# A change to a kernel

A Trainium2 kernel in Tile. Each change is traced through the code before it is run; then its result is given, and at the end why.

## The inputs

The reference program's inputs, by name, type and shape:

~~~text
L0_attn_hidden_states: float32 [2, 1024, 512]
L0_attn_Wq: float32 [512, 1024]
L0_attn_Wk: float32 [512, 1024]
L0_attn_Wv: float32 [512, 2048]
L0_attn_Wg: float32 [512, 2048]
L0_attn_Ws: float32 [512, 1024]
L0_attn_Wo: float32 [2048, 512]
L0_attn_g_norm_weight: float32 [128]
L0_ffn_w_router: float32 [2, 512]
L0_ffn_w_fc: float32 [2, 2048, 512]
L0_ffn_w_proj: float32 [2, 512, 2048]
~~~

## The kernel

This version passes the check below. Parts that the changes do not touch are left out, as marked.

~~~python
from contextlib import ExitStack
import concourse.bass as bass
import concourse.tile as tile
from concourse.ap import dram_disjoint_views
from concourse import mybir
from concourse.bass import ts
from concourse.masks import make_identity
from concourse._compat import with_exitstack
F32 = mybir.dt.float32
AF = mybir.ActivationFunctionType
ALU = mybir.AluOpType
AX = mybir.AxisListType
P = 128
B, T, D = 2, 1024, 512
NT = B * T // P
NBLK = B * T // 512
DC = D // P
NE, HID = 2, 2048
HQ = 512
NHQ = HID // HQ
H, DK, DV, M = 16, 64, 128, 64
HG = 4
NG = H // HG
NPR = HG // 2
NC = T // P
EPS = 1e-5
NSLOT = 17 * P
# ... lines 28 to 35 stand in the diff
    ctx: ExitStack,
    tc: tile.TileContext,
    x_in: bass.AP,
    w_fc: bass.AP,
    w_proj: bass.AP,
    w_router: bass.AP,
    w_q: bass.AP,
    w_ks: bass.AP,
    w_v: bass.AP,
    w_g: bass.AP,
    w_o: bass.AP,
    g_norm: bass.AP,
    out: bass.AP,
):
    nc = tc.nc
    PSUM = bass.MemoryType.PSUM
    const = ctx.enter_context(tc.tile_pool(name="const", bufs=1))
    large = ctx.enter_context(tc.tile_pool(name="large", bufs=14))
    wpool = ctx.enter_context(tc.tile_pool(name="wq", bufs=2))
    work = ctx.enter_context(tc.tile_pool(name="work", bufs=2))
    small = ctx.enter_context(tc.tile_pool(name="small", bufs=3))
    ps2 = ctx.enter_context(tc.tile_pool(name="ps2", bufs=2, space=PSUM))
    ps1 = ctx.enter_context(tc.tile_pool(name="ps1", bufs=1, space=PSUM))
    def token_rows(ph):
        return [large_tile([P, 4, ROW], f"x{ph}_{blk}") for blk in range(NBLK)]
    def large_tile(shape, name):
# ... lines 62 to 73 stand in the diff
    nc.gpsimd.memset(ones, 1.0)
    causal = const.tile([P, NPR, P], F32, tag="causal", name="causal")
    for h in range(NPR):
        nc.gpsimd.affine_select(
            out=causal[:, h, :],
            in_=ones,
            pattern=[[1, P]],
            compare_op=ALU.is_ge,
            fill=0.0,
            base=0,
            channel_multiplier=-1,
# ... lines 85 to 90 stand in the diff
    nc.vector.tensor_tensor(
        wd, wrow[:, :, :, 0].rearrange("p q c -> p c q"),
        wrow[:, :, :, 1].rearrange("p q c -> p c q"), ALU.subtract,
    )
    wd = wd.rearrange("p c q -> p (c q)")
    toki = const.tile([P, NT], mybir.dt.int32, tag="toki", name="toki")
    nc.gpsimd.iota(toki, pattern=[[P, NT]], base=0, channel_multiplier=1)
    tokid = const.tile([P, NT], F32, tag="tokid", name="tokid")
    nc.gpsimd.tensor_copy(tokid, toki)
    tili = const.tile([P, NT], mybir.dt.int32, tag="tili", name="tili")
# ... lines 101 to 113 stand in the diff
    gn = const.tile([P, 1], F32, tag="gn", name="gn")
    nc.sync.dma_start(out=gn, in_=g_norm)
    gnh = const.tile([P, 1], F32, tag="gnh", name="gnh")
    nc.vector.tensor_scalar(gnh, gn, 0.5, None, ALU.mult)
    sk_st, sv_st = [], []
    for b in range(B):
        sk = const.tile([P, NPR, 2 * M], F32, tag=f"sk{b}", name=f"sk{b}")
        sv = const.tile([P, NPR, 2 * DV], F32, tag=f"sv{b}", name=f"sv{b}")
        nc.gpsimd.memset(sk, 0.0)
# ... lines 123 to 128 stand in the diff
    x1_views = dram_disjoint_views(x1, NSLOT // P)
    out_views = dram_disjoint_views(out.rearrange("n p d -> (n p) d"), NSLOT // P)
    def load_w(src, name):
# ... lines 132 to 155 stand in the diff
        return small.tile(shape, dt, tag=tag, name=name, bufs=bufs)
    def load_expert(src, e, ck, name):
        t = large_tile([P, src.shape[2]], name)
        nc.sync.dma_start(
            out=t, in_=src[bass.ds(e * NHQ + ck, 1), :, :].rearrange("o p f -> p (o f)")
# ... lines 161 to 169 stand in the diff
            self.before = small_t([P, NT], "bef", f"bef{ph}")
            self.pos = small_t([P, NT], "pos", f"pos{ph}", mybir.dt.int32)
            self.own = small_t([P, NPASS], "own", f"own{ph}")
            self.seen = self.ranked = self.done = 0
        def feed(self):
            V, i = nc.vector, self.seen
            nm = f"{self.ph}_{i}"
            row = self.rows[i // 4][:, i % 4, :]
            st = small.tile([P, 6], F32, tag="bnst", name=f"bnst{nm}")
            V.bn_stats(st, row[:, 0:D])
            V.bn_aggr(row[:, D : D + 2], st)
            prod = work.tile([P, D], F32, tag="prod", name=f"pr{nm}", bufs=1)
            V.scalar_tensor_tensor(
                prod, row[:, 0:D], row[:, D : D + 1], wd, ALU.subtract, ALU.mult,
                accum_out=row[:, D + 2 : D + 3],
            )
            self.seen += 1
# ... lines 187 to 196 stand in the diff
            g = slice(i0, i0 + n)
            rows = self.rows[i0 // 4][:, i0 % 4 : i0 % 4 + n, :]
            nm = f"{ph}_{i0}"
            V.tensor_scalar(e1[:, g].unsqueeze(2), rows[:, :, D + 2 : D + 3], 0.0, None, ALU.is_lt)
            V.tensor_tensor_scan(
                run[:, g], ones[:, 0:n], e1[:, g],
                run[:, i0 - 1 : i0] if i0 else 0.0, ALU.mult, ALU.add,
            )
            V.tensor_tensor(before[:, g], run[:, g], e1[:, g], ALU.subtract)
# ... lines 206 to 213 stand in the diff
            V.tensor_tensor(self.pos[:, g], r0, r1, ALU.add)
            rstd = rows[:, :, D + 1 : D + 2]
            nc.scalar.activation(rstd, rstd, AF.Sqrt, bias=eps)
            V.reciprocal(rstd, rstd)
            for i in range(i0, i0 + n):
                nc.gpsimd.indirect_dma_start(
                    out=xs_views[i][:, :],
                    out_offset=bass.IndirectOffsetOnAxis(ap=self.pos[:, i : i + 1], axis=0),
                    in_=rows[:, i - i0, :],
# ... lines 223 to 246 stand in the diff
            nc.sync.dma_start(
                out=raw,
                in_=xs[bass.ds(self.first[ps], n * P), :].rearrange("(j p) f -> p j f", p=P),
            )
# ... lines 251 to 258 stand in the diff
            k = small_t([P, 1], "k", f"k{ph}")
# ... lines 260 to 270 stand in the diff
            V.tensor_scalar(f0, own[:, 0:1], float(self.passes[0] * P), None, ALU.mult)
            for j in range(1, NPASS):
                start = float(self.starts[j] * P + REGION)
                V.tensor_scalar(f1, f0, -1.0, start, ALU.mult, ALU.add)
                V.scalar_tensor_tensor(f[:, j : j + 1], f0, 2.0, own[:, j : j + 1], ALU.mult, ALU.mult)
                V.scalar_tensor_tensor(
                    f[:, j : j + 1], own[:, j : j + 1], -start, f[:, j : j + 1], ALU.mult, ALU.add
                )
                V.tensor_tensor(f[:, j : j + 1], f[:, j : j + 1], f1, ALU.add)
                if j < NPASS - 1:
                    V.scalar_tensor_tensor(
                        f0, own[:, j : j + 1], float(self.passes[j] * P), f0, ALU.mult, ALU.add
                    )
            V.tensor_scalar(tab[:, 2 : 2 + NPASS], own, -1.0, 1.0, ALU.mult, ALU.add)
            V.tensor_copy(tab[:, 3 + NPASS :], f[:, 1:])
            ld = nc.sync.value_load
            for e in range(NE):
                end = ld(tab[0:1, e : e + 1], min_val=e * REGION, max_val=e * REGION + NT * P)
                for t in range(1 + e):
                    nc.sync.dma_start(
                        out=xs_views[NT + e][bass.ds(end + t * P, P), :], in_=blank
                    )
            for j in range(1, NPASS):
                self.first.append(ld(
                    tab[0:1, 2 + NPASS + j : 3 + NPASS + j],
# ... lines 296 to 305 stand in the diff
            nc.vector.tensor_tensor(
                d.unsqueeze(2), raw[:, :, D + 1 : D + 2], raw[:, :, D + 2 : D + 3], ALU.mult
            )
            nc.vector.scalar_tensor_tensor(mw, d, -1.0, d, ALU.mult, ALU.min)
# ... lines 310 to 315 stand in the diff
                nc.vector.tensor_scalar(
                    xn, raw[:, j, 0:D], raw[:, j, D : D + 1], raw[:, j, D + 1 : D + 2],
                    ALU.subtract, ALU.mult,
                )
                tp = ps1.tile([P, DC, P], F32, tag="tr", name=f"lt{ph}_{ps}_{j}")
# ... lines 321 to 327 stand in the diff
            nc.scalar.activation(r, h, AF.Relu, scale=0.5)
            t = work.tile([P, n], F32, tag="sq", name=f"t{nm}")
            nc.vector.scalar_tensor_tensor(t, h, 0.5, r, ALU.mult, ALU.add)
            at = work.tile([P, n], F32, tag=A_TAGS[hc], name=f"a{nm}", bufs=3)
            nc.scalar.activation(at, t, AF.Square)
            return at
        def hidden(ps, ck, xT, wfc, a):
            n = PASSES[ps] * P
            for hc in range(HQ // P):
                nm = f"{ph}_{ps}_{ck}_{hc}"
                hp = ps2.tile([P, n], F32, tag="pj", name=f"hp{nm}")
                for dc in range(DC):
                    nc.tensor.matmul(
                        hp,
                        lhsT=wfc[:, dc * HQ + hc * P : dc * HQ + (hc + 1) * P],
                        rhs=xT[:, dc, :],
                        start=(dc == 0), stop=(dc == DC - 1),
                    )
                a.append(activate(hp, hc, nm))
                yield
        def token_sums(ps, xT):
            lo, hi = slice(0, 256), slice(256, 512)
            T = large_tile([P, 4, 2, 256], f"T{ph}_{ps}")
            V = nc.vector
            V.tensor_tensor(T[:, 0], xT[:, 0:2, hi], xT[:, 0:2, lo], ALU.subtract)
            V.tensor_tensor(T[:, 1], xT[:, 2:4, hi], T[:, 0], ALU.subtract)
            V.tensor_tensor(T[:, 2], xT[:, 2:4, hi], xT[:, 0:2, hi], ALU.subtract)
            V.tensor_tensor(T[:, 3], xT[:, 2:4, lo], T[:, 1], ALU.subtract)
            return T
        def weight_sums(ps, ck, wfc):
            w = wfc.rearrange("p (k d h) -> p k d h", k=2, d=2)
            lo, hi = slice(0, 256), slice(256, 512)
            S = large_tile([P, 4, 2, 256], f"S{ph}_{ps}_{ck}")
            G = nc.gpsimd
            G.tensor_tensor(S[:, 0], w[:, 0, :, hi], w[:, 1, :, hi], ALU.add)
            G.tensor_tensor(S[:, 1], S[:, 0], w[:, 0, :, lo], ALU.subtract)
            G.tensor_tensor(S[:, 2], w[:, 0, :, lo], w[:, 0, :, hi], ALU.subtract)
            G.tensor_tensor(S[:, 3], w[:, 1, :, lo], S[:, 1], ALU.subtract)
            return S
        def hidden_fast(ps, ck, xT, T, wfc, S, a):
            w = wfc.rearrange("p (k d h) -> p k d h", k=2, d=2)
            lo, hi = slice(0, 256), slice(256, 512)
            a += [None] * 4
            for q in range(2):
                nm = f"{ph}_{ps}_{ck}_{q}"
                first, second = ts(q, P), slice(256 + q * P, 256 + (q + 1) * P)
                U = ps2.tile([P, 256], F32, tag="pj", name=f"hU{nm}")
                V = ps2.tile([P, 256], F32, tag="pj", name=f"hV{nm}")
                C = ps1.tile([P, 256], F32, tag="st", name=f"hC{nm}")
                def product(bank, left, right, start):
                    for d in range(2):
                        nc.tensor.matmul(
                            bank, lhsT=left[:, d, :], rhs=right[:, d, :],
                            start=start and d == 0, stop=d == 1, skip_group_check=True,
                        )
                def keep(name):
                    t = work.tile([P, 256], F32, tag=name, name=f"{name}{nm}")
                    nc.scalar.copy(t, U)
                    return t
                hA = work.tile([P, 512], F32, tag="oT", name=f"hA{nm}")
                hB = work.tile([P, 512], F32, tag="oT", name=f"hB{nm}")
                product(U, w[:, 0, :, first], xT[:, 0:2, lo], True)
                p1 = keep("rC")
                product(V, S[:, 0, :, first], T[:, 0], True)
                product(C, w[:, 1, :, first], xT[:, 2:4, lo], True)
                nc.vector.tensor_tensor(hA[:, lo], C, p1, ALU.add)
                yield
                product(U, S[:, 1, :, first], T[:, 1], False)
                u2 = keep("e")
                yield
                product(U, S[:, 2, :, first], T[:, 2], False)
                u3 = keep("uT")
                nc.vector.tensor_tensor(hB[:, hi], V, u3, ALU.add)
                yield
                product(U, w[:, 1, :, second], T[:, 3], False)
                nc.scalar.copy(hB[:, lo], U)
                a[q + 2] = activate(hB, q + 2, nm + "b")
                yield
                product(V, S[:, 3, :, first], xT[:, 2:4, hi], False)
                nc.vector.tensor_tensor(hA[:, hi], V, u2, ALU.add)
                a[q] = activate(hA, q, nm + "a")
        def project(ps, ck, a, wp, ops, raw, mw):
            for j in range(PASSES[ps]):
                if ck == 0:
                    pool, tag = OP_TAGS[j]
                    ops.append(pool.tile([P, D], F32, tag=tag, name=f"op{ph}_{ps}_{j}"))
                for hc in range(HQ // P):
                    nc.tensor.matmul(
                        ops[j], lhsT=a[hc][:, ts(j, P)], rhs=wp[:, ts(hc, D)],
                        start=(ck == 0 and hc == 0), stop=(ck == NHQ - 1 and hc == HQ // P - 1),
                    )
                    yield
                if ck == NHQ - 1:
                    y = raw[:, j, 0:D]
                    nc.vector.scalar_tensor_tensor(
# ... lines 423 to 434 stand in the diff
        for ps in range(NPASS):
# ... lines 436 to 489 stand in the diff
                nc.tensor.matmul(
                    pj, lhsT=xT[u.blk][:, dc, ts(u.c % 4, P)], rhs=w[:, ts(dc, 512)],
                    start=(dc == 0), stop=(dc == DC - 1),
                )
            return pj
        def keys_slots(u):
            pj = project_tokens(u, u.wks, "pks")
            u.k = work.tile([P, HG * DK], F32, tag="k", name=f"k{u.nm}")
            nc.scalar.copy(u.k, pj[:, 0 : HG * DK])
            u.E = work.tile([P, HG * M], F32, tag="E", name=f"E{u.nm}", bufs=3)
            nc.vector.tensor_scalar(u.E, pj[:, HG * DK :], -32.0, 32.0, ALU.max, ALU.min)
            nc.scalar.activation(u.E, u.E, AF.Exp)
        def values(u):
            pj = project_tokens(u, u.wv, "pv")
            u.v = work.tile([P, HG * DV], F32, tag="v", name=f"v{u.nm}", bufs=3)
            nc.scalar.copy(u.v, pj)
        def gates(u):
            pj = project_tokens(u, u.wg, "pg")
            th = work.tile([P, HG * DV], F32, tag="th", name=f"th{u.nm}")
            nc.scalar.activation(th, pj, AF.Tanh, scale=0.5)
            u.sg = work.tile([P, HG * DV], F32, tag="sg", name=f"sg{u.nm}", bufs=3)
            nc.vector.scalar_tensor_tensor(u.sg, th, 1.0, pj, ALU.add, ALU.mult)
        def queries(u, prev):
            if u.c % 4:
                u.qT = prev.qT
                return
            u.qT = work.tile([P, NPR, 512], F32, tag="qT", name=f"qT{u.nm}")
            for pr in range(NPR):
                pj = ps2.tile([P, 512], F32, tag="pj", name=f"pq{u.nm}_{pr}")
                for dc in range(DC):
                    c0 = dc * HG * DK + pr * P
                    nc.tensor.matmul(
                        pj, lhsT=u.wq[:, c0 : c0 + P], rhs=xT[u.blk][:, dc, :],
                        start=(dc == 0), stop=(dc == DC - 1),
                    )
                nc.scalar.mul(u.qT[:, pr, :], pj, DK ** -0.5)
        def transpose_keys_slots(u):
            tp = ps1.tile([P, 2 * NPR, P], F32, tag="tr", name=f"tk{u.nm}")
# ... lines 528 to 532 left out
        def masked_products(u, name, lT, rT):
            m = work.tile([P, HG, P], F32, tag="msk", name=f"{name}{u.nm}", bufs=3)
            for j in range(2):
                r = slice(j * 64, (j + 1) * 64)
                pp = ps2.tile([P, NPR, P], F32, tag="at", name=f"{name}p{u.nm}_{j}")
# ... lines 538 to 558 left out
            op = ps1.tile([P, NPR, P], F32, tag="ok", name=f"ok{u.nm}")
# ... lines 560 to 573 left out
        def slot_softmax(u):
            tp = ps1.tile([P, HG, M], F32, tag="st", name=f"ts{u.nm}")
# ... lines 576 to 587 left out
        def update_key_state(u):
            if u.c == NC - 1:
                return
            sp = ps1.tile([P, NPR, 2 * M], F32, tag="st", name=f"skp{u.nm}")
# ... lines 592 to 596 left out
            for j in range(2):
                r, m = slice(j * DK, (j + 1) * DK), ts(j, M)
                st = sk_st[u.b][r, :, m]
# ... lines 600 to 603 left out
        def transpose_u(u):
            tp = ps1.tile([P, NPR, P], F32, tag="tr", name=f"tu{u.nm}")
# ... lines 606 to 609 left out
            u.uT = work.tile([P, NPR, P], F32, tag="uT", name=f"uT{u.nm}")
# ... lines 611 to 613 left out
        def outputs(u):
# ... lines 615 to 627 left out
            sq = work.tile([P, HG, DV], F32, tag="sq", name=f"sq{u.nm}")
            nc.scalar.activation(sq, op, AF.Square)
            ms = small.tile([P, HG, 1], F32, tag="ms", name=f"ms{u.nm}")
            nc.vector.tensor_reduce(ms, sq, AX.X, ALU.add)
            nc.vector.tensor_tensor(ms, ms, u.rs, ALU.mult)
            nc.vector.tensor_tensor(ms, ms, u.rs, ALU.mult)
            nc.scalar.activation(ms, ms, AF.Sqrt, bias=eps, scale=1.0 / DV)
            nc.vector.reciprocal(ms, ms)
            nc.vector.tensor_tensor(ms, ms, u.rs, ALU.mult)
            sg = u.sg.rearrange("p (h v) -> p h v", h=HG)
            nc.gpsimd.tensor_tensor(sg, sg, ms.to_broadcast([P, HG, DV]), ALU.mult)
            u.og = work.tile([P, HG, DV], F32, tag="og", name=f"og{u.nm}")
            nc.vector.tensor_tensor(u.og, op, sg, ALU.mult)
        def update_value_state(u):
            if u.c == NC - 1:
                return
            sp = ps1.tile([P, NPR, DV], F32, tag="st", name=f"svp{u.nm}")
            for h in range(HG):
                j = h % 2
                nc.tensor.matmul(
                    sp[j * M : (j + 1) * M, h // 2, :],
                    lhsT=u.E[:, ts(h, M)], rhs=u.v[:, ts(h, DV)], start=True, stop=True,
                )
            for j in range(2):
                r, v = slice(j * M, (j + 1) * M), ts(j, DV)
                st = sv_st[u.b][r, :, v]
                if u.c == 0:
                    nc.vector.tensor_copy(st, sp[r, :, :])
                else:
                    nc.vector.tensor_tensor(st, sp[r, :, :], st, ALU.add)
        def transpose_out(u):
            tp = ps1.tile([P, HG, P], F32, tag="tr", name=f"to{u.nm}")
            for h in range(HG):
                nc.tensor.transpose(tp[:, h, :], u.og[:, h, :], ident)
            u.oT = work.tile([P, HG, P], F32, tag="oT", name=f"oT{u.nm}")
            nc.scalar.activation(u.oT, tp, AF.Copy, scale=gnh)
        def project_out(u):
            pj = ps2.tile([P, D], F32, tag="pj", name=f"po{u.nm}")
            for h in range(HG):
                nc.tensor.matmul(
                    pj, lhsT=u.oT[:, h, :], rhs=u.wo[:, ts(h, D)],
                    start=(h == 0), stop=(h == HG - 1),
                )
            x = rows[u.blk][:, u.c % 4, 0:D]
            nc.vector.tensor_tensor(x, pj, x, ALU.add)
# ... lines 673 to 680 stand in the diff
                    u.i = b * NC + c
                    u.blk = u.i // 4
# ... lines 683 to 728 stand in the diff
    from concourse.bass_utils import run_bass_kernel_spmd
    a = {k.removeprefix("L0_"): np.asarray(v) for k, v in inputs.items()}
    def columns(w, per):
        return w.reshape(DC, P, -1, per).transpose(2, 1, 0, 3)
    fc = a["ffn_w_fc"].reshape(NE, NHQ, HQ, DC, P).transpose(0, 1, 4, 3, 2)
    proj = a["ffn_w_proj"].reshape(NE, D, NHQ, HQ // P, P).transpose(0, 2, 4, 3, 1)
    ks = np.concatenate(
        [columns(a["attn_Wk"], HG * DK), columns(a["attn_Ws"], HG * M)], axis=3
    )
    laid = {
        "x": a["attn_hidden_states"].reshape(NT, P, D),
        "w_fc": fc.reshape(NE * NHQ, P, DC * HQ),
        "w_proj": proj.reshape(NE * NHQ, P, HQ // P * D),
        "w_router": a["ffn_w_router"].reshape(NE, DC, P).transpose(2, 1, 0).reshape(P, DC * NE),
        "w_q": columns(a["attn_Wq"], HG * DK).reshape(NG, P, -1),
        "w_ks": ks.reshape(NG, P, -1),
        "w_v": columns(a["attn_Wv"], HG * DV).reshape(NG, P, -1),
        "w_g": columns(a["attn_Wg"], HG * DV).reshape(NG, P, -1),
        "w_o": a["attn_Wo"].reshape(NG, HG, DV, D).transpose(0, 2, 1, 3).reshape(NG, P, -1),
        "g_norm": a["attn_g_norm_weight"].reshape(P, 1),
    }
    nc = bacc.Bacc("TRN2", target_bir_lowering=False, num_devices=1)
    arrays, args = {}, []
    for name, v in laid.items():
        v = np.ascontiguousarray(v)
        arrays[f"in_{name}_dram"] = v
        args.append(
            nc.dram_tensor(f"in_{name}_dram", v.shape, mybir.dt.from_np(v.dtype), kind="ExternalInput").ap()
        )
    args.append(nc.dram_tensor("out_0_dram", (NT, P, D), F32, kind="ExternalOutput").ap())
# ... lines 759 to 761 left out
    return r.results[0]["out_0_dram"].reshape(B, T, D)
~~~

## The check

Each version is built for the chip and then run in the instruction-level simulator with its race detector on. The run must end, and the outputs must be finite and agree with the reference within bounds. A version can fail by a data race, a semaphore race, a deadlock, NaN or inf, wrong values, a read of memory that it has not written, or a refusal by the build. The simulator fills memory that was never written with NaN and refuses most reads of bytes that still belong to an earlier tile. Tile gives a tile its slot at its first write; tiles of one tag take their slots in the order in which the code first writes them, while other ready work may be reordered; a deadlock over slots is found when the kernel is built. The race detector takes semaphore waits and drains, with what follows from them, as order. Queue order serves between TensorE's matmuls and transposes, except in the row-tile case below; on another engine it does not order a compute instruction's write after an earlier compute instruction's read, whatever the distance. It also counts as data races, when nothing orders them, two engines on one PSUM bank and 32-partition quadrant, reads included; two matmuls from different row tiles of one tiling mode into one bank and quadrant; and two Pool instructions in which different Q7 cores both read or both write the same 16 partitions, the cores being counted from each operand's start partition. A wait on an engine's compute instruction covers its earlier compute instructions. Most reads of SBUF or PSUM bytes last written under another tensor's name are refused, padding included.

## Change 1, to the kernel above

~~~diff
--- before.py
+++ after.py
@@ -28,8 +28,11 @@
 REGION = NSLOT + P
 ROW = D + 4
 NOTOK = 1 << 20
-FIRST = ((2, 4, 4, 4, 2, 1), (4, 4, 4, 2, 2), 1)
-LAST = ((4, 4, 4, 2, 2, 1), (4, 4, 4, 2, 1, 1), 2)
+def x1_block(blk):
+    return (blk + NBLK // 2) % NBLK
+NTB = T // P
+FIRST = ((2, 4, 2, 4, 1, 4), (4, 4, 4, 2, 2))
+LAST = ((4, 4, 4, 2, 2, 1), (4, 4, 4, 2, 1, 1))
 NPASS = 6
 @with_exitstack
 def tile_macaron(
@@ -62,12 +65,15 @@
         return large.tile(shape, F32, tag="big", name=name)
     rows = token_rows(0)
     wrow = wpool.tile([P, P, DC, NE], F32, tag="wq", name="wrow")
-    nc.scalar.dma_start(
-        out=wrow.rearrange("p q c e -> p (q c e)"),
-        in_=w_router.rearrange("q f -> (q f)").unsqueeze(0).to_broadcast([P, P * DC * NE]),
-    )
     for i in range(NT):
-        (nc.scalar if 0 < i < 4 else nc.sync).dma_start(out=rows[i // 4][:, i % 4, 0:D], in_=x_in[i])
+        (nc.scalar if i in (1, 3) else nc.sync).dma_start(
+            out=rows[i // 4][:, i % 4, 0:D], in_=x_in[i]
+        )
+        if i == 1:
+            nc.sync.dma_start(
+                out=wrow.rearrange("p q c e -> p (q c e)"),
+                in_=w_router.rearrange("q f -> (q f)").unsqueeze(0).to_broadcast([P, P * DC * NE]),
+            )
     ident = const.tile([P, P], F32, tag="ident", name="ident")
     make_identity(nc, ident)
     ones = const.tile([P, P], F32, tag="ones", name="ones")
@@ -85,6 +91,8 @@
         )
     eps = const.tile([P, 1], F32, tag="eps", name="eps")
     nc.gpsimd.memset(eps, EPS)
+    warm = const.tile([P, 1], F32, tag="warm", name="warm")
+    nc.scalar.activation(warm, eps, AF.Sqrt)
     strict = const.tile([P, P], F32, tag="strict", name="strict")
     nc.gpsimd.tensor_tensor(strict, causal[:, 0, :], ident, ALU.subtract)
     wd = const.tile([P, DC, P], F32, tag="wd", name="wd")
@@ -101,13 +109,13 @@
     nc.gpsimd.iota(tili, pattern=[[P, NT]], base=0, channel_multiplier=0)
     tile0 = const.tile([P, NT], F32, tag="tile0", name="tile0")
     nc.gpsimd.tensor_copy(tile0, tili)
-    def number_tokens(rows):
-        for blk in range(NBLK):
-            nc.gpsimd.tensor_copy(
-                rows[blk][:, :, ROW - 1 : ROW].bitcast(mybir.dt.int32),
-                toki[:, ts(blk, 4)].unsqueeze(2),
-            )
-    number_tokens(rows)
+    def number_tokens(rows, blk, to):
+        nc.gpsimd.tensor_copy(
+            rows[blk][:, :, ROW - 1 : ROW].bitcast(mybir.dt.int32),
+            toki[:, ts(to, 4)].unsqueeze(2),
+        )
+    for blk in range(NBLK):
+        number_tokens(rows, blk, x1_block(blk))
     blank = const.tile([P, ROW], F32, tag="blank", name="blank")
     nc.gpsimd.memset(blank[:, 0 : ROW - 1], 0.0)
     nc.gpsimd.memset(blank[:, ROW - 1 : ROW].bitcast(mybir.dt.int32), NOTOK)
@@ -123,6 +131,10 @@
         nc.gpsimd.memset(sv, 0.0)
         sk_st.append(sk)
         sv_st.append(sv)
+    sloti = work.tile([P, 2 * P], mybir.dt.int32, tag="e", name="sloti")
+    nc.gpsimd.iota(sloti, pattern=[[1, 2 * P]], base=0, channel_multiplier=0)
+    slot = work.tile([P, 2 * P], F32, tag="uT", name="slot")
+    nc.gpsimd.tensor_copy(slot, sloti)
     xs = tc.dram_tile([NE * REGION, ROW], F32, name="xs")
     xs_views = dram_disjoint_views(xs, NT + NE)
     x1 = tc.dram_tile([NT * P, D], F32, name="x1")
@@ -132,24 +144,26 @@
         t = large_tile([P, src.shape[1]], name)
         nc.sync.dma_start(out=t, in_=src)
         return t
-    def layernorm_T(x, blk, ph):
-        xT = large_tile([P, DC, 512], f"xnT{ph}_{blk}")
-        for j in range(4):
-            nm = f"{ph}_{blk}_{j}"
-            st = small.tile([P, 6], F32, tag="bnst", name=f"bnst{nm}")
-            nc.vector.bn_stats(st, x[:, j, 0:D])
-            mv = small.tile([P, 2], F32, tag="mv", name=f"mv{nm}")
-            nc.vector.bn_aggr(mv, st)
-            rstd = small.tile([P, 1], F32, tag="rstd", name=f"rstd{nm}")
-            nc.scalar.activation(rstd, mv[:, 1:2], AF.Sqrt, bias=eps)
-            nc.vector.reciprocal(rstd, rstd)
-            xn = work.tile([P, D], F32, tag="og", name=f"xn{nm}")
-            nc.vector.tensor_scalar(xn, x[:, j, 0:D], mv[:, 0:1], rstd, ALU.subtract, ALU.mult)
-            tp = ps1.tile([P, DC, P], F32, tag="tr", name=f"lt{nm}")
-            for dc in range(DC):
-                nc.tensor.transpose(tp[:, dc, :], xn[:, ts(dc, P)], ident)
-            nc.scalar.copy(xT[:, :, ts(j, P)], tp)
-        return xT
+    def layernorm_T(src, xT, b, ph):
+        for blk in range(2 * b, 2 * b + 2):
+            xT[blk] = large_tile([P, DC, 512], f"xnT{ph}_{blk}")
+            for j in range(4):
+                nm = f"{ph}_{blk}_{j}"
+                x = work.tile([P, D], F32, tag="xr", name=f"xr{nm}")
+                nc.sync.dma_start(out=x, in_=src[ts(x1_block(blk) * 4 + j, P), :])
+                st = small.tile([P, 6], F32, tag="bnst", name=f"bnst{nm}")
+                nc.vector.bn_stats(st, x)
+                mv = small.tile([P, 2], F32, tag="mv", name=f"mv{nm}")
+                nc.vector.bn_aggr(mv, st)
+                rstd = small.tile([P, 1], F32, tag="rstd", name=f"rstd{nm}")
+                nc.scalar.activation(rstd, mv[:, 1:2], AF.Sqrt, bias=eps)
+                nc.vector.reciprocal(rstd, rstd)
+                nc.vector.tensor_scalar(x, x, mv[:, 0:1], rstd, ALU.subtract, ALU.mult)
+                tp = ps1.tile([P, DC, P], F32, tag="tr", name=f"ln{nm}")
+                for dc in range(DC):
+                    nc.tensor.transpose(tp[:, dc, :], x[:, ts(dc, P)], ident)
+                nc.scalar.copy(xT[blk][:, :, ts(j, P)], tp)
+                yield
     A_TAGS = ("kET", "v", "sg", "msk")
     OP_TAGS = ((ps2, "at"), (ps2, "at"), (ps1, "ok"), (ps1, "ov"))
     def small_t(shape, tag, name, dt=F32, bufs=2):
@@ -161,9 +175,9 @@
         )
         return t
     class Mixture:
-        def __init__(self, ph, plan):
-            self.ph, self.rows = ph, None
-            self.passes, self.groups, self.lead = plan
+        def __init__(self, ph, plan, split):
+            self.ph, self.rows, self.split = ph, None, split
+            self.passes, self.groups = plan
             self.starts = [sum(self.passes[:j]) for j in range(NPASS)]
             self.e1 = small_t([P, NT], "e1", f"e1{ph}")
             self.run = small_t([P, NT], "run", f"run{ph}")
@@ -187,10 +201,6 @@
             if self.seen == self.ranked + self.groups[self.done]:
                 self.rank(self.groups[self.done])
                 self.done += 1
-                if self.done == self.lead:
-                    self.lead_pass()
-                elif self.done == len(self.groups):
-                    self.rest()
         def rank(self, n):
             V, ph, e1, run, before = nc.vector, self.ph, self.e1, self.run, self.before
             i0 = self.ranked
@@ -206,8 +216,8 @@
             rp = ps1.tile([P, NT], F32, tag="st", name=f"rp{nm}")
             nc.tensor.matmul(rp[:, 0:n], lhsT=strict, rhs=e1[:, g], start=True, stop=False)
             nc.tensor.matmul(rp[:, 0:n], lhsT=ones, rhs=before[:, g], start=False, stop=True)
-            r0 = small_t([P, n], "r0", f"r0{nm}")
-            r1 = small_t([P, n], "r1", f"r1{nm}")
+            r0 = self.r0 = small_t([P, n], "r0", f"r0{nm}")
+            r1 = self.r1 = small_t([P, n], "r1", f"r1{nm}")
             V.tensor_tensor(r0, tokid[:, g], rp[:, 0:n], ALU.subtract)
             V.scalar_tensor_tensor(r1, rp[:, 0:n], float(REGION), r0, ALU.add, ALU.subtract)
             V.tensor_tensor(r1, r1, e1[:, g], ALU.mult)
@@ -223,24 +233,58 @@
                     in_offset=None,
                 )
             self.ranked += n
-        def count(self, name):
-            total = ps1.tile([P, 1], F32, tag="ok", name=f"{name}p{self.ph}")
-            n = self.ranked
-            nc.tensor.matmul(total, lhsT=ones, rhs=self.run[:, n - 1 : n], start=True, stop=True)
+        def count(self, name, *ns):
+            total = ps1.tile([P, len(ns)], F32, tag="ok", name=f"{name}p{self.ph}")
+            for i, n in enumerate(ns):
+                nc.tensor.matmul(
+                    total[:, i : i + 1], lhsT=ones, rhs=self.run[:, n - 1 : n],
+                    start=True, stop=True,
+                )
             return total
         def lead_pass(self):
             V, ph, own = nc.vector, self.ph, self.own
             half = self.passes[0] * P
-            total = self.count("nl")
+            total = self.count("nl", self.ranked)
             tab = small_t([P, 2], "ltab", f"ltab{ph}", mybir.dt.int32)
+            self.base = small_t([P, 1], "base", f"base{ph}")
+            V.tensor_scalar(tab[:, 0:1], total, float(half), None, ALU.is_ge)
+            V.tensor_scalar(self.base, total, float(half), float(REGION), ALU.is_ge, ALU.mult)
+            V.tensor_copy(tab[:, 1:2], self.base)
             V.tensor_scalar(own[:, 0:1], total, float(half), None, ALU.is_lt)
-            V.tensor_scalar(tab[:, 0:1], total, float(half), None, ALU.is_ge)
-            V.tensor_scalar(tab[:, 1:2], total, float(half), float(REGION), ALU.is_ge, ALU.mult)
             ld = nc.sync.value_load
             self.ex = [ld(tab[0:1, 0:1], min_val=0, max_val=1)]
             self.first = [ld(tab[0:1, 1:2], min_val=0, max_val=REGION)]
             self.wfc0 = load_expert(w_fc, self.ex[0], 0, f"wfc{ph}_0_0")
+            self.wp0 = load_expert(w_proj, self.ex[0], 0, f"wp{ph}_0_0")
             self.raw0 = self.load_tokens(0)
+        def pick(self):
+            V, n, s = nc.vector, self.ranked, self.passes[0] * P
+            rel = small_t([P, n], "rel", "rel")
+            V.scalar_tensor_tensor(rel, self.r0, self.base, self.r1, ALU.subtract, ALU.add)
+            one = work.tile([P, n, s], F32, tag="qT", name="one")
+            for i in range(n):
+                last = V.tensor_scalar(one[:, i, :], slot, rel[:, i : i + 1], None, ALU.is_equal)
+            xT = large_tile([P, DC, s], "xsT_0")
+            for half in range(2):
+                pp = ps2.tile([P, 2, s], F32, tag="at", name=f"pick{half}")
+                for dc in range(2):
+                    for i in range(n):
+                        nc.tensor.matmul(
+                            pp[:, dc, :], lhsT=self.xn[i][:, ts(2 * half + dc, P)],
+                            rhs=one[:, i, :], start=(i == 0), stop=(i == n - 1),
+                        )
+                nc.scalar.copy(xT[:, 2 * half : 2 * half + 2, :], pp)
+            return xT, last
+        def normalize(self):
+            self.xn = []
+            for i in range(self.ranked):
+                row = self.rows[0][:, i, :]
+                xn = work.tile([P, D], F32, tag=("og", "sq")[i // 2], name=f"xn0_{i}")
+                nc.vector.tensor_scalar(
+                    xn, row[:, 0:D], row[:, D : D + 1], row[:, D + 1 : D + 2],
+                    ALU.subtract, ALU.mult,
+                )
+                self.xn.append(xn)
         def load_tokens(self, ps):
             n = self.passes[ps]
             raw = large_tile([P, n, ROW], f"xs{self.ph}_{ps}")
@@ -251,8 +295,9 @@
             return raw
         def rest(self):
             V, ph, own = nc.vector, self.ph, self.own
-            n1 = small_t([P, 1], "n1", f"n1s{ph}")
-            V.tensor_copy(n1, self.count("n1"))
+            n1 = small_t([P, 2], "n1", f"n1s{ph}")
+            V.tensor_copy(n1, self.count("n1", NTB, NT))
+            n0, n1 = n1[:, 0:1], n1[:, 1:2]
             tab = small_t([P, 2 + 2 * NPASS], "tab", f"tab{ph}", mybir.dt.int32)
             V.tensor_scalar(tab[:, 0:1], n1, -1.0, float(NT * P), ALU.mult, ALU.add)
             V.tensor_scalar(tab[:, 1:2], n1, float(REGION), None, ALU.add)
@@ -260,11 +305,24 @@
             lt = small_t([P, NT], "lt", f"lt{ph}")
             V.tensor_scalar(lt, tile0, n1, float(NT * P), ALU.add, ALU.is_lt)
             V.tensor_reduce(k, lt, AX.X, ALU.add)
-            for j, cap in enumerate(self.passes):
-                if j:
-                    V.tensor_scalar(own[:, j : j + 1], k, float(cap), None, ALU.is_ge)
-                if j < NPASS - 1:
-                    V.scalar_tensor_tensor(k, own[:, j : j + 1], -float(cap), k, ALU.mult, ALU.add)
+            fixed = [0]
+            if self.split:
+                j = NPASS - 1
+                fixed.append(j)
+                V.tensor_tensor(own[:, j : j + 1], n1, n0, ALU.subtract)
+                V.tensor_scalar(
+                    own[:, j : j + 1], own[:, j : j + 1], float(self.passes[j] * P), None, ALU.is_le
+                )
+            for j in fixed:
+                V.scalar_tensor_tensor(
+                    k, own[:, j : j + 1], -float(self.passes[j]), k, ALU.mult, ALU.add
+                )
+            free = sorted(set(range(NPASS)) - set(fixed), key=lambda j: (-self.passes[j], j))
+            for j in free:
+                cap = float(self.passes[j])
+                V.tensor_scalar(own[:, j : j + 1], k, cap, None, ALU.is_ge)
+                if j != free[-1]:
+                    V.scalar_tensor_tensor(k, own[:, j : j + 1], -cap, k, ALU.mult, ALU.add)
             f0 = small_t([P, 1], "f0", f"f0{ph}")
             f1 = small_t([P, 1], "f1", f"f1{ph}")
             f = small_t([P, NPASS], "f", f"f{ph}")
@@ -296,10 +354,10 @@
                     min_val=0, max_val=NE * REGION - self.passes[j] * P,
                 ))
                 self.ex.append(ld(tab[0:1, 2 + j : 3 + j], min_val=0, max_val=1))
-    def ffn(m, views, feed_rest):
+    def ffn(m, views):
         ph, PASSES = m.ph, m.passes
         first, ex = m.first, m.ex
-        def transpose_tokens(ps, raw):
+        def weigh_tokens(ps, raw):
             n = PASSES[ps]
             mw = small_t([P, n], "mw", f"mw{ph}_{ps}")
             d = small_t([P, n], "d", f"d{ph}_{ps}")
@@ -310,6 +368,9 @@
             nc.scalar.activation(mw, mw, AF.Exp)
             nc.vector.tensor_scalar(mw, mw, 2.0, 2.0, ALU.mult, ALU.add)
             nc.vector.reciprocal(mw, mw)
+            return mw
+        def transpose_tokens(ps, raw):
+            n = PASSES[ps]
             xT = large_tile([P, DC, n * P], f"xsT{ph}_{ps}")
             for j in range(n):
                 xn = work.tile([P, D], F32, tag="og", name=f"xn{ph}_{ps}_{j}")
@@ -321,7 +382,7 @@
                 for dc in range(DC):
                     nc.tensor.transpose(tp[:, dc, :], xn[:, ts(dc, P)], ident)
                 nc.scalar.copy(xT[:, :, ts(j, P)], tp)
-            return xT, mw
+            return xT
         def activate(h, hc, nm):
             n = h.shape[-1]
             r = work.tile([P, n], F32, tag="th", name=f"r{nm}")
@@ -423,12 +484,15 @@
                         y, ops[j], mw[:, j : j + 1], y, ALU.mult, ALU.add
                     )
                     tok = raw[:, j, ROW - 1 : ROW].bitcast(mybir.dt.int32)
+                    to, most = views[m.starts[ps] + j], NT * P - 1
+                    if m.split and ps == NPASS - 1:
+                        to, most = to[0:T, :], T - 1
                     nc.gpsimd.indirect_dma_start(
-                        out=views[m.starts[ps] + j],
+                        out=to,
                         out_offset=bass.IndirectOffsetOnAxis(ap=tok, axis=0),
                         in_=y,
                         in_offset=None,
-                        bounds_check=NT * P - 1,
+                        bounds_check=most,
                         oob_is_err=False,
                     )
         pending = None
@@ -436,54 +500,74 @@
             ops = []
             for ck in range(NHQ):
                 if ps == 0 and ck == 0:
-                    wfc, raw = m.wfc0, m.raw0
-                    xT, mw = transpose_tokens(0, raw)
-                    while feed_rest and m.seen < NT:
-                        m.feed()
+                    wfc, wp, raw = m.wfc0, m.wp0, m.raw0
+                    if m.split:
+                        m.normalize()
+                        xT, last = m.pick()
+                    else:
+                        xT = transpose_tokens(0, raw)
                 else:
                     wfc = load_expert(w_fc, ex[ps], ck, f"wfc{ph}_{ps}_{ck}")
-                wp = load_expert(w_proj, ex[ps], ck, f"wp{ph}_{ps}_{ck}")
-                if ck == 1 and ps + 1 < NPASS:
+                    wp = load_expert(w_proj, ex[ps], ck, f"wp{ph}_{ps}_{ck}")
+                if ck == (0 if ps else 2) and ps + 1 < NPASS:
                     raw_next = m.load_tokens(ps + 1)
                 a = []
                 if PASSES[ps] == 4:
                     if ck == 0:
-                        T = token_sums(ps, xT)
-                    steps = hidden_fast(ps, ck, xT, T, wfc, weight_sums(ps, ck, wfc), a)
+                        Ts = token_sums(ps, xT)
+                    steps = hidden_fast(ps, ck, xT, Ts, wfc, weight_sums(ps, ck, wfc), a)
                 else:
                     steps = hidden(ps, ck, xT, wfc, a)
+                yield ps, ck
                 for _ in steps:
                     for _ in range(2 if PASSES[ps] == 4 and pending else 0):
                         next(pending, None)
+                    yield ps, ck
+                if ps == 0 and ck == 0:
+                    mw = weigh_tokens(0, raw)
+                    if m.split:
+                        with tc.issue_after(last.ins):
+                            while m.seen < NT:
+                                m.feed()
+                if ps == 0 and ck == 1:
+                    m.rest()
                 if ck == NHQ - 1 and ps + 1 < NPASS:
-                    xT_next, mw_next = transpose_tokens(ps + 1, raw_next)
+                    mw_next = weigh_tokens(ps + 1, raw_next)
+                    xT_next = transpose_tokens(ps + 1, raw_next)
                 for _ in pending or ():
                     pass
                 pending = project(ps, ck, a, wp, ops, raw, mw)
-            raw, xT, mw = raw_next, xT_next, mw_next
+            if ps + 1 < NPASS:
+                raw, xT, mw = raw_next, xT_next, mw_next
         for _ in pending:
             pass
     class Unit:
         pass
-    def attention(ph, then):
-        rows = then.rows = token_rows(ph)
-        xT = []
-        for blk in range(NBLK):
+    class Attention:
+        def __init__(self, ph):
+            self.ph, self.rows, self.xT, self.weights = ph, [None] * NBLK, [None] * NBLK, {}
+        def norm(self, b):
+            return layernorm_T(x1, self.xT, b, self.ph)
+        def load_rows(self, blk):
+            self.rows[blk] = large_tile([P, 4, ROW], f"x{self.ph}_{blk}")
             for j in range(4):
-                dma = nc.scalar if blk == 0 else nc.sync
-                dma.dma_start(out=rows[blk][:, j, 0:D], in_=x1[ts(blk * 4 + j, P), :])
-            xT.append(layernorm_T(rows[blk], blk, ph))
-        number_tokens(rows)
-        weights = {}
-        def group_weights(g):
-            if g not in weights:
-                wq = wpool.tile([P, DC * HG * DK], F32, tag="wq", name=f"wq{g}")
+                nc.sync.dma_start(
+                    out=self.rows[blk][:, j, 0:D], in_=x1[ts(x1_block(blk) * 4 + j, P), :]
+                )
+            number_tokens(self.rows, blk, blk)
+        def group_weights(self, b, g):
+            if (b, g) not in self.weights:
+                wq = wpool.tile([P, DC * HG * DK], F32, tag="wq", name=f"wq{b}_{g}")
+                wks = load_w(w_ks[g], f"wks{b}_{g}")
                 nc.sync.dma_start(out=wq, in_=w_q[g])
-                weights[g] = (
-                    load_w(w_ks[g], f"wks{g}"), wq, load_w(w_v[g], f"wv{g}"),
-                    load_w(w_g[g], f"wg{g}"), load_w(w_o[g], f"wo{g}"),
-                )
-            return weights[g]
+                self.weights[b, g] = (
+                    wks, wq, load_w(w_v[g], f"wv{b}_{g}"),
+                    load_w(w_g[g], f"wg{b}_{g}"), load_w(w_o[g], f"wo{b}_{g}"),
+                )
+            return self.weights[b, g]
+    def attention(att, then, then_steps):
+        rows, xT = att.rows, att.xT
+        then.rows = rows
         def project_tokens(u, w, name):
             pj = ps2.tile([P, 512], F32, tag="pj", name=f"{name}{u.nm}")
             for dc in range(DC):
@@ -673,8 +757,8 @@
             if u.g == NG - 1:
                 then.feed()
         units = []
-        for g in range(NG):
-            for b in range(B):
+        for b in range(B):
+            for g in range(NG):
                 for c in range(NC):
                     u = Unit()
                     u.g, u.b, u.c = g, b, c
@@ -683,46 +767,73 @@
                     u.nm = f"_{g}_{u.i}"
                     units.append(u)
         n = len(units)
+        norm = att.norm(1)
         for i in range(n + 2):
             cur = units[i] if i < n else None
             mid = units[i - 1] if 1 <= i <= n else None
             old = units[i - 2] if i >= 2 else None
+            def step():
+                if not cur:
+                    next(then_steps)
             if mid:
                 slot_scores(mid)
             if cur:
-                cur.wks, cur.wq, cur.wv, cur.wg, cur.wo = group_weights(cur.g)
+                cur.wks, cur.wq, cur.wv, cur.wg, cur.wo = att.group_weights(cur.b, cur.g)
                 keys_slots(cur)
+            step()
             if mid:
                 slot_softmax(mid)
             if old:
                 transpose_out(old)
             if cur:
                 values(cur)
+            step()
             if mid:
                 transpose_u(mid)
             if old:
                 project_out(old)
+            step()
             if mid:
                 update_key_state(mid)
                 slot_weights(mid)
             if cur:
                 gates(cur)
+            step()
             if mid:
                 outputs(mid)
                 update_value_state(mid)
+            step()
             if cur:
                 transpose_keys_slots(cur)
                 running_sum(cur, mid)
                 queries(cur, mid)
                 scores(cur)
-    first_mixture = Mixture(0, FIRST)
-    last_mixture = Mixture(2, LAST)
+                if cur.g == NG - 1 and cur.b == 0:
+                    next(norm)
+                if cur.g == 0 and cur.c in (1, 2):
+                    att.load_rows(2 * cur.b + cur.c - 1)
+                if cur.g == NG - 1 and cur.b == B - 1:
+                    if cur.c == 2:
+                        then.lead_pass()
+                    elif cur.c == 4:
+                        next(then_steps)
+    first_mixture = Mixture(0, FIRST, True)
+    last_mixture = Mixture(2, LAST, False)
+    att = Attention(1)
     first_mixture.rows = rows
     for i in range(FIRST[1][0]):
         first_mixture.feed()
-    ffn(first_mixture, x1_views, True)
-    attention(1, last_mixture)
-    ffn(last_mixture, out_views, False)
+    first_mixture.lead_pass()
+    norm = att.norm(0)
+    for ps, ck in ffn(first_mixture, x1_views):
+        if ps == NPASS - 1 and ck >= 2:
+            next(norm, None)
+    for _ in norm:
+        pass
+    last_steps = ffn(last_mixture, out_views)
+    attention(att, last_mixture, last_steps)
+    for _ in last_steps:
+        pass
 def kernel(**inputs):
     import numpy as np
     import concourse.bacc as bacc
~~~

### Trace

1. Hunks in order.
- Constants: `x1_block` swaps batch halves; FIRST passes become (2,4,2,4,1,4); lead index dropped.
- Input DMAs: `wrow` moves to the sync queue.
- `warm`: one Sqrt of `eps`.
- `number_tokens`: per block, with a target block.
- `sloti` (tag "e"), `slot` (tag "uT"), both [P,256].
- `layernorm_T`: generator reading x1 through new tag "xr", PSUM "tr".
- `Mixture`: `split` flag; `feed` no longer calls `lead_pass` or `rest`.
- `rank`: keeps `r0`, `r1`.
- `count` with several columns ("ok"); `lead_pass` adds `base`, `wp0`; new `pick` ("qT", "at", "big") and `normalize` ("og", "sq").
- `rest`: `n0`, `n1`, fixed and free passes.
- `weigh_tokens` split from `transpose_tokens`.
- `project`: the last split pass scatters to `to[0:T, :]`.
- `ffn` becomes a generator; class `Attention`; weights per (b, g).
- Unit order: b outer, g inner.
- Attention loop: `step()` advances `then_steps`, using "pj", "st", "oT", "rC", "e", "uT".
- Driver.

2. Constants. `warm` reads `eps` after its memset. `slot` is written by `nc.gpsimd.tensor_copy(slot, sloti)` and read only in `pick`. First pass 0 has size 2 and runs `hidden`, so `keep("e")` and `keep("uT")` first come in pass 1, after those reads. No slot of "e" or "uT" is held too long.

3. `lead_pass` and `pick`, first mixture. ranked = 4, so 512 tokens, half = 256. If `total` ≥ 256, expert 1 has at least 256 tokens and base = REGION; otherwise expert 0 has more than 256 and base = 0. `rel = (r0 - base) + r1` equals `pos - base`, as `pos = r0 + r1`. Each of slots 0..255 matches exactly one token. `one` is [P,4,256] = 4096 B, equal to qT's [P,2,512]. `xn` takes og, og, sq, sq, which fills two slots of each tag. `pp` is [P,2,256] fp32, one 2 KiB bank. The Trainium skill, "PSUM — Partial Sum Buffer", states that a first matmul clears the bank's written-bits but not its data. The dc = 0 group has ended (`stop=(i == n - 1)`) before dc = 1 starts, so its sum survives. The two `count` columns are single matmuls and close the same way.

4. Does `T` in `to[0:T, :]` mean the constant? The loop variable in `ffn` is now `Ts`, and the `T` in `token_sums` is local to it. `T` = 1024 there.

5. Early x1 reads. `norm(0)` reads blocks `x1_block(0)` = 2 and `x1_block(1)` = 3, rows 1024..2047. It starts at ps = 5, ck ≥ 2. The scatters of pass 4 are drained at ps = 5, ck = 0, so they precede it in the code. Pass 5 writes rows 0..1023 only, under `bounds_check=most`. Its owner is expert 0 when `n1 - n0` ≤ 512, which leaves expert 0 at least 512 batch-1 tokens; otherwise expert 1 has more than 512. Batch-1 tokens rank last, so the owner's last four tiles hold batch-1 tokens or blanks. The passes sum to 17 tiles, matching NSLOT.

6. Generator counts. `next(norm)` runs 8 times at b = 0, g = 3, and `layernorm_T` yields 2 × 4 = 8 times. `load_rows` runs at g = 0, c = 1 and 2, before `project_out` of c = 0 at c = 2. At b = 1, g = 3, c = 2, nine rows are fed and eight ranked: 1024 tokens, half = 512, so `lead_pass` is sound. At c = 4, `next(then_steps)` runs `transpose_tokens`, `token_sums`, `weight_sums` and stops at the `yield ps, ck` before the steps. `hidden_fast` has been created but has written nothing.

7. Pool "big", 14 slots, at that point: rows 2 and 3, xT 3, four weights, `wfc0`, `wp0`, `raw0`, `xsT`, `T`, `S` make 13, once rows 0 and 1 are scattered. It fits. The SBUF total grows by 4 KiB for "xr"; several tags are allocated in lines left out, so the total cannot be formed.

8. Trip i = n = 64: cur is None, mid is c = 7, old is c = 6. LAST pass 0 has size 4, so each `step()` runs one segment of `hidden_fast`, q = 0. Code order:
- step 1: `product(U, ...)` and `product(V, ...)` first write U and V, tag "pj"; `tensor_tensor(hA[:, lo], C, p1, ALU.add)` first writes hA, tag "oT".
- `transpose_out(old)`: `activation(u.oT, tp, ...)` first writes oT of c = 6, tag "oT".
- step 2: U accumulates, `keep("e")`.
- `project_out(old)`: `pj = ps2.tile(..., tag="pj")`, matmuls with `lhsT=u.oT[:, h, :]`.
- step 3: `tensor_tensor(hB[:, hi], V, u3, ALU.add)` first writes hB, tag "oT".
- step 4: `nc.scalar.copy(hB[:, lo], U)`, the last read of U.
- step 5: `product(V, S[:, 3], ...)`, `tensor_tensor(hA[:, hi], V, u2)`, `activate(hA, ...)`.

9. Slots. `ps2` has `bufs=2`, and "pj" is first written in the order U, V, po. `work` has `bufs=2`, neither "oT" call overrides it, and the order is hA, oT(c6), hB. Can the third tile of each tag get a slot?
- po needs U or V released.
- U is released after the copy into `hB[:, lo]`, which needs hB's slot.
- V is released after it is read into `hB[:, hi]`, which needs hB's slot too.
- hB needs hA or oT(c6) released.
- oT(c6) is released after po's matmuls, which need po's slot.
- hA is released after `activate(hA)`, which follows `hA[:, hi] = V + u2`. That follows the second `product(V, ...)`, and this write must wait for the earlier read of V into `hB[:, hi]`.
Every path returns to hB or po.

10. Can reordering break it? Other ready work may move, but hB cannot be first written before oT(c6), nor po before V. The step-3 product into U and `keep("uT")` may run early and free neither "pj" nor "oT". The cycle uses printed lines only and holds on every schedule.

11. Remaining places. The last `feed` comes at i = 65, before step 8; step 9 ends ck = 0 and step 10 enters ck = 1, so `m.rest()` follows all 16 feeds. In i = 65, q = 1 starts at step 5 with U, V and hA, then `transpose_out` and `project_out` of c = 7 meet the same shortage. Whether `last.ins` suits `issue_after` depends on the builder and is not decided here.

12. Weighing. The slot cycle of steps 8 to 10 is certain and is found when the kernel is built, ahead of any simulated race or wrong value. A refusal for SBUF space is only possible and cannot be shown from the printed lines. The forecast is a deadlock over the "pj" and "oT" slots where `hidden_fast` is interleaved with the attention tail.

Verdict before the run: it deadlocks (chance of passing: 4 in 100).

### Result

The version deadlocked.

~~~text
DeadlockException: Deadlock detected!
Tile po_3_14_11462 (needed by I-11463, InstMatmult from kernel.py::751) is waiting for a slot of tag 'pj' of pool 'ps2' (bufs=2); all of that tag's slots are held by hU2_0_0_0_11421, hV2_0_0_0_11422.
Tile hB2_0_0_0_11425 (needed by I-11494, InstTensorTensor from kernel.py::461) is waiting for a slot of tag 'oT' of pool 'work' (bufs=2); all of that tag's slots are held by hA2_0_0_0_11424, oT_3_14_11451.
If the tiles on a line above must be live at the same time, raise bufs= for their tag or give some of them another tag.
  line 870, in kernel: with tile.TileContext(nc) as tc:
~~~

## Trying a fix

Step 9 found this cycle: po_3_14 is the c = 6 output waiting on "pj" behind hU2_0_0_0 and hV2_0_0_0; hB2_0_0_0 waits on "oT" behind hA2_0_0_0 and oT_3_14. Moving tail po to "tr" breaks it. Separately, `count` inside `rest` reuses ops[2]'s held "ok".

~~~diff
--- before.py
+++ after.py
@@ -235,5 +235,5 @@
             self.ranked += n
         def count(self, name, *ns):
-            total = ps1.tile([P, len(ns)], F32, tag="ok", name=f"{name}p{self.ph}")
+            total = ps1.tile([P, len(ns)], F32, tag="st", name=f"{name}p{self.ph}")
             for i, n in enumerate(ns):
                 nc.tensor.matmul(
@@ -746,6 +746,7 @@
             u.oT = work.tile([P, HG, P], F32, tag="oT", name=f"oT{u.nm}")
             nc.scalar.activation(u.oT, tp, AF.Copy, scale=gnh)
-        def project_out(u):
-            pj = ps2.tile([P, D], F32, tag="pj", name=f"po{u.nm}")
+        def project_out(u, tail):
+            pool, tag = (ps1, "tr") if tail else (ps2, "pj")
+            pj = pool.tile([P, D], F32, tag=tag, name=f"po{u.nm}")
             for h in range(HG):
                 nc.tensor.matmul(
@@ -792,5 +793,5 @@
                 transpose_u(mid)
             if old:
-                project_out(old)
+                project_out(old, cur is None)
             step()
             if mid:
~~~

Both tail outputs leave "pj", so oT frees for hB; "tr" is likely free after the uT copy. In LAST, sixteen advances of `project` hold ops[2] on "ok" before `rest`; its count would wait for ck = 3, behind `raw_next`, which needs that count. Count on "st" follows a released C. No bank is added. Left-out uses of these tags and untested numerics remain the risk. Chance of passing: 70 in 100.

The patched version passed the check.

The run confirms that the two changes together let the build finish and the check pass; it was not run on a chip, and neither change was tried alone, so the wait on "ok" is not proven. The patch cures the slot cycle and keeps the interleaving. It gives up po's two-slot tag in the tail: "tr" has one slot. That "tr" comes free after the uT copy was likely, from left-out lines.

## Why change 1 failed

The deciding rule is the check's: tiles of one tag are first written in the order of the code, so no reordering of other ready work can free a slot here. In the kernel before the change the same lines were safe because `ffn(last_mixture, ...)` began after `attention` returned. The wait on "ok" follows the same rule by the code, with `ps1` at `bufs=1`; before the change `rest` ran from `feed`, ahead of the last `ffn`.

On a chip. The build stops while the instructions are being ordered, so no program exists and nothing reaches a chip.

The trace in hindsight. The forecast was right. Steps 8 and 9 decided it: they name both waits that the message prints. Some details are wrong without touching the forecast. In step 6, the `load_rows` at c = 2 comes after `project_out` of c = 0 in that trip; only the one at c = 1 comes before it, and the block loaded at c = 2 is first used by c = 4. In step 11, q = 1 starts at step 5, which is in i = 64, and step 9 already enters ck = 1, up to its `yield ps, ck`. The trace also missed the wait on "ok" in `rest`: step 11 checked only that `m.rest()` follows the feeds. Step 7's count of 13 recounts: by c = 4 the eight tiles of rows 0 and 1 have been ranked, and `rank` scatters them. The message names no wait on "big" and no space refusal. Step 11's shortage at c = 7 was not reported separately, though `cur is None` covers that trip too. The patched version passed in the simulator with `last.ins`, `pick` and the early x1 reads left as they were.

To carry over. When a generator's steps are interleaved into another stage loop, list for each shared pool tag the order of first writes and the last read of each tile. A tile held across a `yield` occupies its slot while the other loop allocates from the same tag, so check whether the release of the held tile needs anything that waits for the new allocation, through that tag alone or through others.
